# A change to a kernel

A Trainium2 kernel in raw Bass. Each change is traced through the code before it is run; then its result is given, and at the end why.

## The inputs

From the reference program:

~~~python
kernel_name = 'mk_xattn_ffn_d1_seqx_r8_9993b8'
~~~

The reference program's inputs, by name, type and shape:

~~~text
x: float32 [8, 256, 128]
ctx_512: float32 [8, 256, 64]
L0_xattn_Wk: float32 [128, 128]
L0_xattn_bk: float32 [128]
L0_xattn_Wq: float32 [128, 128]
L0_xattn_bq: float32 [128]
L0_xattn_Wv: float32 [128, 128]
L0_xattn_bv: float32 [128]
L0_xattn_Wck: float32 [64, 128]
L0_xattn_bck: float32 [128]
L0_xattn_Wcq: float32 [128, 128]
L0_xattn_bcq: float32 [128]
L0_xattn_Wcv: float32 [64, 128]
L0_xattn_bcv: float32 [128]
L0_xattn_Wp: float32 [128, 128]
L0_xattn_bp: float32 [128]
L0_ffn_w12: float32 [8, 256, 128]
L0_ffn_w3: float32 [8, 128, 128]
L0_ffn_shared_w1: float32 [512, 128]
L0_ffn_shared_w2: float32 [512, 128]
L0_ffn_shared_w3: float32 [128, 512]
L0_ffn_router_w: float32 [8, 128]
L0_ffn_expert_bias: float32 [8]
~~~

## The kernel

This version passes the check below. Parts that the changes do not touch are left out, as marked.

~~~python
from contextlib import ExitStack
import concourse.bass as bass
from concourse import mybir
ALU = mybir.AluOpType
ACT = mybir.ActivationFunctionType
AX_X = mybir.AxisListType.X
F32 = mybir.dt.float32
F32R = mybir.dt.float32r
BF16 = mybir.dt.bfloat16
P = 128
B, T, C = 8, 256, 128
CC = 64
H, D = 16, 8
NT = T // P
GH = 4
NG = H // GH
UNITS = 2 * NG
QUAD = P // GH
EXPERTS, HID, SHARED = 8, 128, 512
CHUNKS = SHARED // HID + EXPERTS
PAIRS = CHUNKS // 2
SHARED_PAIRS = SHARED // HID // 2
SCALE = float(D) ** -0.5
EPS = 1e-5
MASKED = -1e30
COPIES = 3
ONE = COPIES
SLOTS = UNITS
def max_pass(s):
    return ((s + 2) % SLOTS, 0 if s < SLOTS - 2 else 1)
def shift_of(s):
    return ((s + 1) % SLOTS, 0 if s < SLOTS - 1 else 1)
def values_of(s):
    return ((s - 1) % SLOTS, 0 if s > 0 else -1)
def pair_of(s):
# ... lines 36 to 48 stand in the diff
          ("hidden", 2), ("bank_c", "yT"), ("w3", 1), ("hidden", 3), ("bank_c", "out"), ("w3", 2),
          ("warm", 16), ("bank_c", "x2T"), ("w3", 3), ("hidden", 4), ("bank_c", "route"), ("hidden", 5), ("w3", 4)]
         + [(step, i) for k in range(6, 10) for step, i in (("hidden", k), ("w3", k - 1))] + [("w3", 9)])
SETS = 3
WARM_EXP, WARM_MAX, FIRST_WARM = {3: 1, 4: 2}, {}, 1
class Turn:
    def __init__(self, eng, t, loop):
        self.eng, self.t, self.loop, self.known = eng, t, loop, {}
    def has(self, off):
        return self.loop or 0 <= self.t + off < B
    def at(self, t):
        return not self.loop and self.t == t
    def n(self, off, part=1, of=1):
        if not self.loop:
            return of * (self.t + off) + part
        key = (of, of * off + part)
        if key not in self.known:
            self.known[key] = self.eng.snap(self.t * of + (of * off + part))
        return self.known[key]
    def users_before(self, uses, name):
        at = [u[0] for u in uses].index(name)
# ... lines 70 to 77 left out
def wait(eng, sem, n):
    if not isinstance(n, int) or n > 0:
        eng.wait_ge(sem, n)
def wait_apart(eng, sem, n, passed):
    wait(eng, sem, n)
    eng.sem_inc(passed, 1)
# ... lines 84 to 95 left out
def attention_moe_program(nc, x, ctx_in, Wk, bk, Wq, bq, Wv, bv, Wck, bck, Wcq, bcq, Wcv, bcv, Wp, bp,
                          w12, w3, shared_w1, shared_w2, shared_w3, router_w, expert_bias, out):
    with ExitStack() as stack:
        def sb(name, shape, dt=F32):
            return stack.enter_context(nc.sbuf_tensor(name, shape, dt))
        def sem(name):
            return stack.enter_context(nc.semaphore(name))
# ... lines 103 to 105 left out
        later_keys = sb("later_keys", [P, T])
        masked_s = sb("masked_s", [P, GH, T + P])
# ... lines 108 to 110 left out
        earlier = sb("earlier", [P, EXPERTS, EXPERTS])
# ... lines 112 to 124 left out
        router_hi = sb("router_hi", [P, EXPERTS], F32R)
        router_lo = sb("router_lo", [P, EXPERTS], F32R)
        w12_raw = sb("w12_raw", [P, PAIRS, 2, 2, C])
        w12_hi = sb("w12_hi", [P, PAIRS, 2, 2, HID], F32R)
        w12_lo = sb("w12_lo", [P, PAIRS, 2, 2, HID], F32R)
        w3_raw = sb("w3_raw", [P, CHUNKS, HID])
        w3T = sb("w3T", [P, CHUNKS, C])
        xin = sb("xin", [P, NT, C])
        stats1 = sb("stats1", [P, NT, 6])
        mv1 = sb("mv1", [P, NT, 2])
        var1 = sb("var1", [P, NT])
        rstd1 = sb("rstd1", [P, NT])
        xn = sb("xn", [P, NT, C])
        xT = sb("xT", [P, 2, T], F32R)
        cin = sb("cin", [P, NT, C])
        cT = sb("cT", [CC, 2, T], F32R)
        nat = sb("nat", [P, 2, 4, T], F32R)
        qk = sb("qk", [P, UNITS, 2, T], F32R)
        qs = sb("qs", [P, 2, T], F32R)
        vs = sb("vs", [P, 2, NT, H, QUAD])
        shifts = sb("shifts", [P, NT, P])
        probs = [sb(f"probs{i}", [P, GH, 2 * T]) for i in range(2)]
        yT = sb("yT", [P, UNITS, T])
# ... lines 148 to 159 left out
        x2T = sb("x2T", [P, 2, T], F32R)
# ... lines 161 to 171 left out
        S = stack.enter_context(nc.psum_tensor("S", [P, GH, 512], F32))
        A = stack.enter_context(nc.psum_tensor("A", [P, 512], F32))
        Bk = stack.enter_context(nc.psum_tensor("Bk", [P, 512], F32))
# ... lines 175 to 180 left out
        consts = sem("consts")
# ... lines 182 to 186 left out
        router_ready = sem("router_ready")
        raw_T = sem("raw_T")
        raw_hi = sem("raw_hi")
        raw_lo = sem("raw_lo")
        dve_passed = sem("dve_passed")
        pool_passed = sem("pool_passed")
        x_in = sem("x_in")
# ... lines 194 to 196 left out
        scores = [sem(f"scores{u}") for u in range(UNITS)]
        shift_T = [sem(f"shift_T{u}") for u in range(UNITS)]
        placed = [sem(f"placed{u}") for u in range(UNITS)]
        valued = [sem(f"valued{u}") for u in range(UNITS)]
        ffn = [sem(f"ffn{p}") for p in range(PAIRS)]
        exped = [sem(f"exped{u}") for u in range(UNITS)]
        yT_ready = [sem(f"yT_ready{u}") for u in range(UNITS)]
        ffn_th = [sem(f"ffn_th{p}") for p in range(PAIRS)]
        reduced = [sem(f"reduced{u}") for u in range(UNITS)]
        shifted = [sem(f"shifted{u}") for u in range(UNITS)]
        ffn_h1 = [sem(f"ffn_h1{p}") for p in range(PAIRS)]
        hid_ready = [sem(f"hid_ready{p}") for p in range(PAIRS)]
        summed = [sem(f"summed{p}") for p in range(PAIRS)]
        SUM_STEPS = [1] * SHARED_PAIRS + [2 * NT] * (PAIRS - SHARED_PAIRS)
        masked = [sem(f"masked{u}") for u in range(NG)]
        ln1 = sem("ln1")
        rstd1_ready = sem("rstd1_ready")
# ... lines 214 to 252 left out
        def kept(u):
            return 3 * P if u < NG else 4 * P
        RAW_BANKS = PAIRS + CHUNKS // 4
        N_CONSTS = 7
        def raw_banks(s):
            return [s] if s < SLOTS - 1 else list(range(s, RAW_BANKS))
        block = stack.enter_context(nc.Block())
        @block.sync
        def _(sp):
            def load_x(b):
                sp.dma_start(xin[:, :, :], x[b].rearrange("(t p) c -> p t c", p=P)).then_inc(x_in, 16)
# ... lines 264 to 284 left out
            def place(turn, u):
# ... lines 286 to 293 left out
                if turn.has(0):
                    wait(sp, scores[u], turn.n(0, 4, 4))
# ... lines 296 to 298 left out
            def one_turn(turn):
                t = turn.t
                if turn.loop or 0 <= t + 2 < B:
                    wait(sp, ln1, turn.n(1, 6, 6))
# ... lines 303 to 305 left out
                if turn.has(-2):
                    wait(sp, summed[PAIRS - 1], turn.n(-2, SUM_STEPS[-1], SUM_STEPS[-1]))
# ... lines 308 to 320 left out
        def _(pe):
# ... lines 322 to 327 left out
            def raw_bank(i):
                if i == 0:
                    pe.wait_ge(v_ready[0], 1)
                    pe.wait_ge(w_ffn_in, 16 * 12)
                    nc.tensor.transpose(Bk[:, 0:EXPERTS], router_raw[:, :], ident[0:EXPERTS, 0:EXPERTS])
                wait(pe, raw_hi, i)
                wait(pe, raw_lo, min(i, PAIRS))
                for k in range(4):
                    block_ = (w12_raw[:, i, k // 2, k % 2, :] if i < PAIRS else w3_raw[:, 4 * (i - PAIRS) + k, :])
                    mm = nc.tensor.transpose(A[:, k * P:(k + 1) * P], block_, ident[:, :])
                mm.then_inc(raw_T, 1)
            def exp_scores(u, half):
                for j in (2 * half, 2 * half + 1):
                    r = slice(QUAD * j, QUAD * (j + 1))
                    nc.tensor.matmul(S[:, j, 0:T], qk[r, u, 1, 0:P], qs[r, u % 2, :], start=True, stop=True)
                    q0 = P if u < NG else 0
                    mm = nc.tensor.matmul(S[:, j, T:2 * T - q0], qk[r, u, 1, P:T], qs[r, u % 2, q0:T],
                                          start=False, stop=True, skip_group_check=True)
                return mm
            def max_scores(u, half):
                js = (2 * half, 2 * half + 1)
                for j in js:
# ... lines 350 to 354 left out
                    else:
                        for q in range(NT):
                            mm = nc.tensor.matmul(S[:, j, q * T:(q + 1) * T], qk[r, u, 0, q * P:(q + 1) * P],
                                                  qk[r, u, 1, :], start=(q == 0), stop=True,
                                                  skip_group_check=(q > 0))
                return mm
            pe.wait_ge(consts, 1)
# ... lines 362 to 367 left out
                    nc.tensor.matmul(bank[:, 0:T], ident_bf[:, :], causal[:, :].unsqueeze(1).broadcast_to([P, 2, P]),
                                     start=True, stop=True)
            def keep_warm(turn, s, counts):
                if turn.at(0) and s >= 2 or turn.at(1) and s <= 4:
                    bank, n = Bk, FIRST_WARM
                elif turn.loop or turn.t >= 2 or turn.at(1) and s > 5:
                    bank, n = A, counts.get(s, 0)
# ... lines 375 to 392 stand in the diff
                    wait(pe, x2T_hi, turn.n(o))
                    wait(pe, x2T_lo, turn.n(o))
                if w == 0 and p == 0 and turn.at(1):
                    pe.wait_ge(raw_hi, RAW_BANKS)
                    pe.wait_ge(raw_lo, PAIRS)
                if w == 1 and i == 0:
                    if p > 0:
                        wait(pe, summed[p - 1], turn.n(o, SUM_STEPS[p - 1], SUM_STEPS[p - 1]))
                    elif turn.loop or turn.t + o > 0:
                        wait(pe, summed[PAIRS - 1], turn.n(o - 1, SUM_STEPS[-1], SUM_STEPS[-1]))
                bank = pair_banks[i % SETS][w]
                for c in range(2):
                    mm = parts(bank[:, c * T:(c + 1) * T],
                               three(w12_hi[:, p, w, c, :], w12_lo[:, p, w, c, :], x2T[:, 0, :], x2T[:, 1, :]))
                mm.then_inc(ffn[p], 1)
            def shift_rows(turn, s):
                u, o = shift_of(s)
                if turn.has(o):
                    wait(pe, reduced[u], turn.n(o, 2, 2))
                    wait_bank(pe, turn, Y_USES, y_free, f"shift{u}")
                    for qt in range(NT):
# ... lines 414 to 430 stand in the diff
                if turn.has(o):
                    wait_bank(pe, turn, Y_USES, y_free, f"value{u}")
                    wait(pe, exped[u], turn.n(o, 2, 2))
                    if u < NG:
                        wait(pe, masked[u], turn.n(o))
                    kind, g = divmod(u, NG)
                    if g == 0:
                        wait(pe, v_ready[kind], turn.n(o))
                    for kt in range(NT):
                        for j in range(GH):
                            q0 = P * kt if kind == 0 else 0
                            mm = nc.tensor.matmul(Y[QUAD * j:QUAD * (j + 1), q0:T], vs[:, kind, kt, GH * g + j, :],
                                                  probs[u % 2][:, j, kt * T:(kt + 1) * T - q0],
                                                  start=(kt == 0), stop=(kt == NT - 1))
                    mm.then_inc(valued[u], 1)
# ... lines 446 to 460 left out
            def bank_c(turn, use):
# ... lines 462 to 465 left out
                if name == "xT":
                    wait(pe, ln1, turn.n(o, 6, 6))
# ... lines 468 to 515 left out
                elif name.startswith("tokens"):
                    kind, tt = divmod(int(name[-1]), NT)
                    wait(pe, yT_ready[NG * kind + NG - 1], turn.n(o))
                    wait_bank(pe, turn, C_USES, c_free, name)
                    for g in range(NG):
                        mm = nc.tensor.transpose(bank[:, g * P:(g + 1) * P],
                                                 yT[:, NG * kind + g, tt * P:(tt + 1) * P], ident[:, :])
                    mm.then_inc(tokens, 1)
                elif name == "out":
# ... lines 525 to 529 left out
                elif name == "route":
                    wait(pe, x2T_hi, turn.n(o))
                    wait(pe, x2T_lo, turn.n(o))
                    wait_bank(pe, turn, C_USES, c_free, name)
                    for tt in range(NT):
                        hi, lo = (x2T[:, i, tt * P:(tt + 1) * P] for i in range(2))
                        mm = parts(bank[:, tt * EXPERTS:(tt + 1) * EXPERTS],
                                   [(hi, router_hi[:, :]), (lo, router_hi[:, :]), (hi, router_lo[:, :])])
# ... lines 538 to 544 stand in the diff
                        if s not in (0, 2):
# ... lines 546 to 570 stand in the diff
                    if step == "hidden":
                        if 0 < i < SETS:
                            wait(pe, exped[UNITS - 1], turn.n(-1, i, 2))
                        elif i >= SETS:
                            p, o = LAST_PAIRS[i - SETS]
                            wait(pe, summed[p], turn.n(o, SUM_STEPS[p], SUM_STEPS[p]))
                        if i > 0:
                            hidden(turn, LAST_PAIRS[i], 0, i)
                        hidden(turn, LAST_PAIRS[i], 1, i)
                    elif step == "w3":
                        w3_product(turn, LAST_PAIRS[i], i)
                    elif step == "values":
                        values(turn, 0)
                    elif step == "warm":
                        fill(Y, i)
                    else:
                        bank_c(turn, (i, -1))
            turns(pe, one_turn, drain)
        @block.scalar
        def _(act):
# ... lines 591 to 594 left out
            act.dma_start(ebias[:, :], expert_bias.rearrange("(a c) -> a c", a=1).broadcast_to([P, EXPERTS])).then_inc(w_bias_in, 16)
            act.wait_ge(consts, 1)
            nc.scalar.copy(perm[:, :].rearrange("p (q g) -> p q g", g=NG),
                           ident[:, :].rearrange("p (g q) -> p q g", g=NG)).then_inc(perm_ready, 1)
            act.wait_ge(consts_dve, 1)
            nothing = shifts[:, :, :].rearrange("p t q -> p (t q)").unsqueeze(1).broadcast_to([P, UNITS, T])
            nc.scalar.activation(qk[:, :, 1, :], nothing, ACT.Identity, bias=one_row[:, 0:1]).then_inc(qk_filled, 1)
            nc.scalar.copy(qk[:, :, 0, :], nothing).then_inc(qk_filled, 1)
            act.wait_ge(w_bias_in, 16 * 8)
            def from_bank_c(turn, use):
                if use is None or not turn.has(use[1]):
                    return
                name, o = use
                bank = bank_of(turn, name)
                if name == "xT":
                    wait(act, xT_ps, turn.n(o))
                    nc.scalar.copy(xT[:, 0, :], bank[:, 0:T]).then_inc(xT_hi, 1)
                elif name == "yT":
                    wait(act, yT_ps, turn.n(o))
                    nc.scalar.copy(y_sumT[:, :], bank[:, 0:T]).then_inc(yT_sb, 1)
                elif name == "cT":
                    wait(act, cT_ps, turn.n(o))
                    nc.scalar.copy(cT[:, 0, :], bank[0:CC, 0:T]).then_inc(cT_hi, 1)
                elif name == "x2T":
                    wait(act, x2T_ps, turn.n(o))
                    nc.scalar.copy(x2T[:, 0, :], bank[:, 0:T]).then_inc(x2T_hi, 1)
                elif name in ("qk", "qkc"):
                    kind = 0 if name == "qk" else 1
                    if turn.at(-1):
                        act.wait_ge(consts_dve, 3)
                    wait(act, proj_ps[kind], turn.n(o))
                    for i in range(2):
                        nc.scalar.activation(nat[:, kind, 2 * i, :], bank[:, i * T:(i + 1) * T], ACT.Identity,
                                             bias=bias_col[:, 2 * kind + i:2 * kind + i + 1]).then_inc(proj_hi[kind], 1)
                elif name == "route":
                    wait(act, route_ps, turn.n(o))
                    nc.scalar.activation(route_t[:, :, :].rearrange("p t e -> p (t e)"), bank[:, 0:NT * EXPERTS],
                                         ACT.Tanh, scale=0.5).then_inc(route_th, 1)
            def tanh_h1(turn, pair, i=0):
                p, o = pair
                wait(act, ffn[p], turn.n(o, 1, 3))
                nc.scalar.activation(th[i % SETS][:, :], pair_banks[i % SETS][0], ACT.Tanh, scale=0.5).then_inc(ffn_th[p], 1)
            def values(turn, s):
                u, o = values_of(s)
# ... lines 639 to 669 stand in the diff
                    if step == "hidden" and i > 0:
                        tanh_h1(turn, LAST_PAIRS[i], i)
                    elif step == "values":
                        values(turn, 0)
                    elif step == "bank_c":
                        from_bank_c(turn, (i, -1))
            turns(act, one_turn, drain)
        @block.vector
        def _(dve):
            def low_part(dst, src, hi):
                return nc.vector.tensor_tensor(dst, src, hi.bitcast(F32), ALU.subtract)
            def normalise(turn, off, done, base, of, src, stats, mv, dst, rstd_ready, rstd, first):
                if first:
                    for tt in range(NT):
                        nc.vector.bn_stats(stats[:, tt, :], src[:, tt, :]).then_inc(done, 1)
                    for tt in range(NT):
                        wait_apart(dve, done, turn.n(off, base + tt + 1, of), dve_passed)
                        nc.vector.bn_aggr(mv[:, tt, :], stats[:, tt, :]).then_inc(done, 1)
                else:
                    wait(dve, rstd_ready, turn.n(off, 2, 2))
                    for tt in range(NT):
                        nc.vector.tensor_scalar(dst[:, tt, :], src[:, tt, :], mv[:, tt, 0:1], rstd[:, tt:tt + 1],
                                                ALU.subtract, ALU.mult).then_inc(done, 1)
            def from_bank_c(turn, use):
# ... lines 694 to 697 left out
                if name == "xT":
                    wait(dve, xT_hi, turn.n(o))
                    low_part(xT[:, 1, :], bank[:, 0:T], xT[:, 0, :]).then_inc(xT_lo, 1)
                elif name == "cT":
                    wait(dve, cT_hi, turn.n(o))
                    low_part(cT[:, 1, :], bank[0:CC, 0:T], cT[:, 0, :]).then_inc(cT_lo, 1)
                elif name == "x2T":
                    wait(dve, x2T_hi, turn.n(o))
                    low_part(x2T[:, 1, :], bank[:, 0:T], x2T[:, 0, :]).then_inc(x2T_lo, 1)
                elif name in ("qk", "qkc"):
                    kind = 0 if name == "qk" else 1
                    for i in range(2):
                        wait(dve, proj_hi[kind], turn.n(o, 2, 2))
                        nc.vector.scalar_tensor_tensor(
                            out=nat[:, kind, 2 * i + 1, :], in0=bank[:, i * T:(i + 1) * T],
                            scalar=bias_col[:, 2 * kind + i:2 * kind + i + 1], in1=nat[:, kind, 2 * i, :].bitcast(F32),
                            op0=ALU.add, op1=ALU.subtract).then_inc(proj_lo[kind], 1)
                elif name in ("v", "vc"):
                    kind = 0 if name == "v" else 1
                    wait(dve, v_ps[kind], turn.n(o))
                    if not turn.loop and turn.t + o == 0:
                        dve.wait_ge(consts, N_CONSTS)
                    for kt in range(NT):
                        r_ = nc.vector.tensor_tensor(
                            vs[:, kind, kt, :, 0:D], bank[:, kt * P:(kt + 1) * P].rearrange("p (h d) -> p h d", d=D),
                            bias_row[:, kind, :].rearrange("p (h d) -> p h d", d=D), ALU.add)
                    r_.then_inc(v_ready[kind], 1)
# ... lines 725 to 735 left out
                elif name == "out":
                    wait(dve, out_ps, turn.n(o))
                    wait(dve, xresb_ready, turn.n(o))
                    nc.vector.tensor_tensor(x1[:, :, :].rearrange("p t c -> p (t c)"), bank[:, 0:T],
                                            xresb[:, :, :].rearrange("p t c -> p (t c)"), ALU.add).then_inc(ln2, 1)
# ... lines 741 to 748 left out
            def choose(turn, o):
                wait(dve, routed, turn.n(o, 6, 8))
                nc.vector.reduce_sum(rank[:, :, :], above[:, :, :, :], AX_X).then_inc(routed, 1)
# ... lines 752 to 754 left out
            def activate(turn, pair, i=0):
                p, o = pair
                wait(dve, ffn_th[p], turn.n(o))
                nc.vector.scalar_tensor_tensor(out=act1[i % SETS][:, :], in0=th[i % SETS][:, :], scalar=1.0,
                                               in1=pair_banks[i % SETS][0],
                                               op0=ALU.add, op1=ALU.mult).then_inc(ffn_h1[p], 1)
# ... lines 761 to 766 left out
            def add_up(turn, pair, i=0):
# ... lines 768 to 770 left out
                if p < SHARED_PAIRS:
# ... lines 772 to 776 left out
                    nc.vector.tensor_tensor(acc[:, :, :].rearrange("p t c -> p (t c)"), bank[:, 0:T],
                                            before[:, :, :].rearrange("p t c -> p (t c)"),
                                            ALU.add).then_inc(summed[p], 1)
                else:
# ... lines 781 to 785 left out
                    for c in range(2):
                        for tt in range(NT):
# ... lines 788 to 791 left out
                            nc.vector.scalar_tensor_tensor(out=acc[:, tt, :], in0=bank[:, k * P:(k + 1) * P],
                                                           scalar=gates[:, tt, e:e + 1], in1=acc[:, tt, :],
                                                           op0=ALU.mult, op1=ALU.add).then_inc(summed[p], 1)
            def by_place(w):
                return w.rearrange("p a (q g) -> p a q g", g=NG)
            def by_unit(w):
                return w.rearrange("p a (g q) -> p a q g", g=NG)
            first = Turn(dve, 0, False)
            dve.wait_ge(x_in, 16)
            normalise(first, 0, ln1, 0, 6, xin, stats1, mv1, xn, rstd1_ready, rstd1, True)
            dve.wait_ge(consts, 4)
            nc.vector.reduce_sum(one_row[:, :], one_build[:, :], AX_X).then_inc(consts_dve, 1)
            nc.vector.tensor_copy(ident_bf[:, :], ident[:, :]).then_inc(consts_dve, 1)
            normalise(first, 0, ln1, 0, 6, xin, stats1, mv1, xn, rstd1_ready, rstd1, False)
# ... lines 806 to 808 left out
                      (wx_hi[:, 3, :], wx_lo[:, 3, :], wx[:, 3, :]),
                      (wc_hi[:, 1, :], wc_lo[:, 1, :], wc[:, 1, :])]
            for hi, lo, whole in splits:
                nc.vector.tensor_copy(hi, whole).then_inc(w_split, 1)
            dve.wait_ge(w_split, 4)
            for hi, lo, whole in splits:
                nc.vector.tensor_tensor(lo, whole, hi.bitcast(F32), ALU.subtract).then_inc(w_split, 1)
            dve.wait_ge(bias_ps, 1)
# ... lines 817 to 892 stand in the diff
            def drain(turn):
                for step, i in DRAIN:
                    if step == "hidden":
                        activate(turn, LAST_PAIRS[i], i)
                        times_h2(turn, LAST_PAIRS[i], i)
                    elif step == "w3":
                        add_up(turn, LAST_PAIRS[i], i)
                    elif step == "bank_c":
                        if i == "x2T":
                            normalise(turn, -1, ln2, 1, 7, x1, stats2, mv2, x2n, rstd2_ready, rstd2, False)
                        from_bank_c(turn, (i, -1))
                        if i == "route":
                            compare(turn, -1)
                    if (step, i) == ("hidden", 5):
# ... lines 907 to 909 left out
        def _(pool):
            def select(dst, compare, fill, base, pattern, step):
                return nc.gpsimd.affine_select(out=dst, in_=dst, compare_op=compare, fill=fill, base=base,
                                               pattern=pattern, channel_multiplier=step)
            def rstd(turn, off, stats_done, part, of, mv, var, dst, ready):
                wait_apart(pool, stats_done, turn.n(off, part, of), pool_passed)
                nc.gpsimd.tensor_scalar(var[:, :], mv[:, :, 1], EPS, None, ALU.add).then_inc(ready, 1)
                wait(pool, ready, turn.n(off, 1, 2))
                nc.gpsimd.tensor_tensor(dst[:, :], var[:, :], half_power[:, :], ALU.pow).then_inc(ready, 1)
            def route(turn, o, step):
                if step == 0:
                    wait_apart(pool, route_th, turn.n(o), pool_passed)
                    nc.gpsimd.tensor_scalar(score[:, :, :], route_t[:, :, :], 0.5, 0.5, ALU.mult,
                                            ALU.add).then_inc(routed, 1)
                    wait(pool, routed, turn.n(o, 1, 8))
                    nc.gpsimd.tensor_tensor(biased[:, :, :], score[:, :, :],
                                            ebias[:, :].unsqueeze(1).broadcast_to([P, NT, EXPERTS]),
                                            ALU.add).then_inc(routed, 1)
                else:
                    wait(pool, routed, turn.n(o, 4, 8))
                    nc.gpsimd.tensor_tensor(tied[:, :, :, :], tied[:, :, :, :],
                                            earlier[:, :, :].unsqueeze(1).broadcast_to([P, NT, EXPERTS, EXPERTS]),
                                            ALU.mult).then_inc(routed, 1)
                    wait(pool, routed, turn.n(o, 5, 8))
                    nc.gpsimd.tensor_tensor(above[:, :, :, :], above[:, :, :, :], tied[:, :, :, :],
                                            ALU.add).then_inc(routed, 1)
# ... lines 936 to 939 left out
            nc.gpsimd.memset(later_keys[:, :], 0.0).then_inc(built, 1)
            nc.gpsimd.memset(cin[:, :, CC:C], 0.0).then_inc(built, 1)
            nc.gpsimd.memset(shifts[:, :, :], 0.0).then_inc(built, 1)
            pool.wait_ge(built, 1)
            select(ident[:, :], ALU.not_equal, 1.0, 0, [[-1, P]], 1).then_inc(consts, 1)
            pool.wait_ge(built, 6)
            select(one_build[:, :], ALU.not_equal, 1.0, -ONE, [[-QUAD, GH]], 1).then_inc(consts, 1)
            select(causal[:, :], ALU.is_ge, MASKED, 0, [[-1, P]], 1).then_inc(consts, 1)
            nc.gpsimd.memset(half_power[:, :], -0.5).then_inc(consts, 1)
            pool.wait_ge(consts, 4)
            rstd(Turn(pool, 0, False), 0, ln1, 4, 6, mv1, var1, rstd1, rstd1_ready)
            select(later_keys[:, P:T], ALU.is_ge, MASKED, 0, [[-1, P]], 1).then_inc(consts, 1)
# ... lines 952 to 954 left out
            nc.gpsimd.memset(vs[:, :, :, :, D:D + 1], 1.0).then_inc(consts, 1)
            select(earlier[:, :, :], ALU.is_gt, 0.0, 0, [[1, EXPERTS], [-1, EXPERTS]], 0).then_inc(consts, 1)
            pool.wait_ge(w_bias_in, 16 * 8)
            def one_turn(turn):
                for s in range(SLOTS):
                    if s == 3 and turn.has(-1):
                        rstd(turn, -1, ln2, 5, 7, mv2, var2, rstd2, rstd2_ready)
                    if s < NG and turn.has(0):
                        wait_apart(pool, exped[s], turn.n(0, 2, 2), pool_passed)
                        diag = probs[s % 2][:, :, :].rearrange("p h (b q) -> p h b q", b=2)[:, :, :, 0:P]
                        select(diag, ALU.is_ge, 0.0, 0, [[0, GH], [0, 2], [1, P]], -1).then_inc(masked[s], 1)
                    if s == 1 and turn.has(-1):
                        wait(pool, normed, turn.n(-1, 4, 4))
                        nc.gpsimd.tensor_tensor(y_sum[:, :, :], y_tok[:, 0], y_tok[:, 1], ALU.add).then_inc(y_summed, 1)
                        wait(pool, xres_in, turn.n(-1, 16, 16))
# ... lines 970 to 982 stand in the diff
        'L0_xattn_bp', 'L0_ffn_w12', 'L0_ffn_w3', 'L0_ffn_shared_w1', 'L0_ffn_shared_w2', 'L0_ffn_shared_w3',
        'L0_ffn_router_w', 'L0_ffn_expert_bias']
_OUT = (B, T, C)
def kernel(**inputs):
    import numpy as _np
    import concourse.bacc as _bacc
    from concourse import mybir as _mybir
# ... lines 990 to 1000 left out
~~~

## The check

Each version is built for the chip and then run in the instruction-level simulator with its race detector on. The run must end, and the outputs must be finite and agree with the reference within bounds. A version can fail by a data race, a semaphore race, a deadlock, NaN or inf, wrong values, a read of memory that it has not written, or a refusal by the build. The simulator fills memory that was never written with NaN and refuses most reads of bytes that still belong to an earlier tile.

## Change 1, to the kernel above

~~~diff
--- before.py
+++ after.py
@@ -36,13 +36,13 @@
     return {5: (0, -1), 6: (1, -1), 0: (2, -2), 1: (3, -2), 2: (4, -2), 3: (5, -2)}.get(s)
 def h1_of(s):
     return {4: (0, -1), 5: None, 7: (2, -1), 0: None}.get(s, pair_of(s))
-EARLY = [("xT", 1), ("tokens3", -1), ("yT", -1), ("vc", 0), None, ("v", 1), ("qkc", 1), ("tokens0", 0)]
-LATE = [("tokens2", -1), ("qk", 1), ("out", -1), ("x2T", -1), ("cT", 1), ("route", -1), None, ("tokens1", 0)]
+EARLY = [("xT", 1), ("tokens3", -1), ("yT", -1), ("vc", 0), ("cT", 1), ("v", 1), ("qkc", 1), ("tokens0", 0)]
+LATE = [("tokens2", -1), ("qk", 1), ("out", -1), ("x2T", -1), None, ("route", -1), None, ("tokens1", 0)]
 C_USES = [use for s in range(SLOTS)
           for use in (EARLY[s], LATE[s]) if use]
 FIRST_USES = [name for name, off in C_USES if off == 1]
 Y_USES = [use for s in range(SLOTS)
-          for use in ((f"shift{shift_of(s)[0]}", shift_of(s)[1]), (f"value{values_of(s)[0]}", values_of(s)[1]))]
+          for use in ((f"shift{shift_of(s)[0]}", shift_of(s)[1]), (f"value{values_of(s)[0]}", values_of(s)[1]))[::1 if pair_of(s) else -1]]
 LAST_PAIRS = ([(p, -2) for p in sorted(pair_of(s)[0] for s in range(SLOTS) if pair_of(s) and pair_of(s)[1] == -2)]
               + [(p, -1) for p in range(PAIRS)])
 DRAIN = ([("values", 0), ("hidden", 0), ("bank_c", "tokens2"), ("hidden", 1), ("bank_c", "tokens3"), ("w3", 0),
@@ -375,18 +375,17 @@
                 else:
                     return
                 fill(bank, n)
-            def exp_pass(turn, s):
+            def exp_pass(turn, s, half):
                 if turn.has(0):
-                    for half in range(2):
-                        if half == 0:
-                            wait(pe, shifted[s], turn.n(0))
-                        keep_warm(turn, s, WARM_EXP)
-                        un, on = shift_of(s)
-                        if turn.has(on):
-                            wait(pe, reduced[un], turn.n(on, half + 1, 2))
-                        else:
-                            wait(pe, exped[s - 1], turn.n(0, half + 1, 2))
-                        exp_scores(s, half).then_inc(scores[s], 1)
+                    if half == 0:
+                        wait(pe, shifted[s], turn.n(0))
+                    keep_warm(turn, s, WARM_EXP)
+                    un, on = shift_of(s)
+                    if turn.has(on):
+                        wait(pe, reduced[un], turn.n(on, half + 1, 2))
+                    else:
+                        wait(pe, exped[s - 1], turn.n(0, half + 1, 2))
+                    exp_scores(s, half).then_inc(scores[s], 1)
             def hidden(turn, pair, w, i=0):
                 p, o = pair
                 if w == 0 and p == 0:
@@ -414,17 +413,24 @@
                         mm = nc.tensor.transpose(Y[:, qt * P:(qt + 1) * P], shifts[:, qt, :], ident[:, :])
                     mm.then_inc(shift_T[u], 1)
             def maxima(turn, s, half):
-                u, o = max_pass(s)
+                u, o = shift_of(s) if half else max_pass(s)
                 if turn.has(o):
                     if half == 0:
                         wait(pe, placed[u], turn.n(o, 16 * COPIES, 16 * COPIES))
                         if turn.at(-1) and u == 0:
                             pe.wait_ge(consts_dve, 2)
                     keep_warm(turn, s, WARM_MAX)
-                    if turn.has(0):
-                        wait(pe, exped[s], turn.n(0, half + 1, 2))
-                    elif u > 0:
-                        wait(pe, reduced[u - 1], turn.n(o, half + 1, 2))
+                    if half == 0:
+                        if turn.has(0):
+                            wait(pe, exped[s], turn.n(0, 1, 2))
+                        elif u > 0:
+                            wait(pe, reduced[u - 1], turn.n(o, 1, 2))
+                    elif s > 0 and turn.has(0):
+                        wait(pe, exped[s - 1], turn.n(0, 2, 2))
+                    elif s == 0 and turn.has(-1):
+                        wait(pe, exped[UNITS - 1], turn.n(-1, 2, 2))
+                    elif s == 0:
+                        wait(pe, reduced[0], turn.n(0, 2, 2))
                     max_scores(u, half).then_inc(scores[u], 1)
             def values(turn, s):
                 u, o = values_of(s)
@@ -538,7 +544,8 @@
                     mm.then_inc(route_ps, 1)
             def one_turn(turn):
                 for s in range(SLOTS):
-                    exp_pass(turn, s)
+                    exp_pass(turn, s, 0)
+                    maxima(turn, s, 1)
                     if pair_of(s):
                         if h1_of(s) and turn.has(h1_of(s)[1]):
                             hidden(turn, h1_of(s), 0)
@@ -546,25 +553,29 @@
                             bank_c(turn, EARLY[s])
                         if turn.has(pair_of(s)[1]):
                             hidden(turn, pair_of(s), 1)
-                        if s in (0, 2):
+                        if s == 0:
                             bank_c(turn, EARLY[s])
+                        if turn.at(0):
+                            for i in raw_banks(s):
+                                raw_bank(i)
                         shift_rows(turn, s)
-                        for half in range(2):
-                            maxima(turn, s, half)
+                        if s == 2:
+                            bank_c(turn, EARLY[s])
+                    else:
+                        values(turn, s)
+                        if turn.has(h1_of(s)[1]):
+                            hidden(turn, h1_of(s), 0)
+                        if turn.at(0):
+                            for i in raw_banks(s):
+                                raw_bank(i)
+                        shift_rows(turn, s)
+                        bank_c(turn, EARLY[s])
+                    maxima(turn, s, 0)
+                    exp_pass(turn, s, 1)
+                    if pair_of(s):
                         values(turn, s)
                         if turn.has(pair_of(s)[1]):
                             w3_product(turn, pair_of(s))
-                    else:
-                        shift_rows(turn, s)
-                        maxima(turn, s, 0)
-                        if turn.has(h1_of(s)[1]):
-                            hidden(turn, h1_of(s), 0)
-                        bank_c(turn, EARLY[s])
-                        maxima(turn, s, 1)
-                        values(turn, s)
-                    if turn.at(0):
-                        for i in raw_banks(s):
-                            raw_bank(i)
                     bank_c(turn, LATE[s])
             def drain(turn):
                 for step, i in DRAIN:
@@ -639,31 +650,41 @@
                 if turn.has(o):
                     wait(act, valued[u], turn.n(o))
                     nc.scalar.copy(yT[:, u, :], Y[:, :]).then_inc(yT_ready[u], 1)
+            def exponential(turn, s, half):
+                if turn.has(0):
+                    hs = slice(2 * half, 2 * half + 2)
+                    wait(act, scores[s], turn.n(0, 3 + half, 4))
+                    if half == 0:
+                        v, o = values_of(s - 1) if s > 0 else (SLOTS - 2, -1)
+                        wait(act, valued[v], turn.n(o if s != 1 else -1))
+                    nc.scalar.activation(probs[s % 2][:, hs, 0:kept(s)], S[:, hs, 0:kept(s)], ACT.Exp,
+                                         scale=SCALE).then_inc(exped[s], 1)
+            def raw_weights(i):
+                act.wait_ge(raw_T, i + 1)
+                if i == 0:
+                    nc.scalar.copy(router_hi[:, :], Bk[:, 0:EXPERTS]).then_inc(router_ready, 1)
+                if i < PAIRS:
+                    nc.scalar.copy(w12_hi[:, i].rearrange("p a b i -> p (a b i)"), A[:, :]).then_inc(raw_hi, 1)
+                else:
+                    k = 4 * (i - PAIRS)
+                    nc.scalar.mul(w3T[:, k:k + 4, :].rearrange("p k i -> p (k i)"), A[:, :], 0.5).then_inc(raw_hi, 1)
             def one_turn(turn):
                 for s in range(SLOTS):
-                    if turn.has(0):
-                        for half in range(2):
-                            hs = slice(2 * half, 2 * half + 2)
-                            wait(act, scores[s], turn.n(0, 3 + half, 4))
-                            if half == 0:
-                                v, o = values_of(s - 1) if s > 0 else (SLOTS - 2, -1)
-                                wait(act, valued[v], turn.n(o if s != 1 else -1))
-                            nc.scalar.activation(probs[s % 2][:, hs, 0:kept(s)], S[:, hs, 0:kept(s)], ACT.Exp,
-                                                 scale=SCALE).then_inc(exped[s], 1)
+                    exponential(turn, s, 0)
+                    if not pair_of(s):
+                        values(turn, s)
                     if h1_of(s) and turn.has(h1_of(s)[1]):
                         tanh_h1(turn, h1_of(s))
-                    from_bank_c(turn, EARLY[s])
-                    values(turn, s)
+                    if pair_of(s) and s != 2:
+                        from_bank_c(turn, EARLY[s])
                     if turn.at(0):
                         for i in raw_banks(s):
-                            act.wait_ge(raw_T, i + 1)
-                            if i == 0:
-                                nc.scalar.copy(router_hi[:, :], Bk[:, 0:EXPERTS]).then_inc(router_ready, 1)
-                            if i < PAIRS:
-                                nc.scalar.copy(w12_hi[:, i].rearrange("p a b i -> p (a b i)"), A[:, :]).then_inc(raw_hi, 1)
-                            else:
-                                k = 4 * (i - PAIRS)
-                                nc.scalar.mul(w3T[:, k:k + 4, :].rearrange("p k i -> p (k i)"), A[:, :], 0.5).then_inc(raw_hi, 1)
+                            raw_weights(i)
+                    if not pair_of(s) or s == 2:
+                        from_bank_c(turn, EARLY[s])
+                    exponential(turn, s, 1)
+                    if pair_of(s):
+                        values(turn, s)
                     from_bank_c(turn, LATE[s])
             def drain(turn):
                 for step, i in DRAIN:
@@ -817,76 +838,81 @@
             nc.vector.tensor_copy(bias_col[:, :], Y[:, 0:4]).then_inc(consts_dve, 1)
             dve.wait_ge(consts_dve, 3)
             dve.wait_ge(w_bias_in, 16 * 8)
+            def reduce_half(turn, s, half):
+                u, o = shift_of(s) if half else max_pass(s)
+                if not turn.has(o):
+                    return
+                hs = slice(2 * half, 2 * half + 2)
+                if u < NG:
+                    wait_apart(dve, scores[u], turn.n(o, half + 1, 4), dve_passed)
+                else:
+                    wait(dve, scores[u], turn.n(o, half + 1, 4))
+                if turn.at(-1) and u == 0 and half == 0:
+                    dve.wait_ge(consts, 5)
+                dst = shifts[:, :, :].rearrange("p q (j r) -> p q j r", r=QUAD)[:, :, hs, ONE]
+                if u < NG:
+                    for k in range(2):
+                        for q in (1, 0):
+                            keys = T if q else P
+                            j = 2 * half + k
+                            r_ = nc.vector.tensor_tensor_reduce(
+                                out=masked_s[:, j, T - q * T:T - q * T + keys], in0=S[:, j, T - q * T:T - q * T + keys],
+                                in1=later_keys[:, T - keys:T], scale=1.0, scalar=MASKED,
+                                op0=ALU.add, op1=ALU.max, accum_out=dst[:, q, k:k + 1])
+                    r_.then_inc(reduced[u], 1)
+                else:
+                    nc.vector.tensor_reduce(dst.rearrange("p q j -> p j q"),
+                                            S[:, hs, :].rearrange("p j (q k) -> p j q k", q=NT),
+                                            AX_X, ALU.max).then_inc(reduced[u], 1)
+            def raw_low_part(i):
+                dve.wait_ge(raw_hi, i + 1)
+                if i == 0:
+                    low_part(router_lo[:, :], Bk[:, 0:EXPERTS], router_hi[:, :])
+                low_part(w12_lo[:, i].rearrange("p a b i -> p (a b i)"), A[:, :],
+                         w12_hi[:, i].rearrange("p a b i -> p (a b i)")).then_inc(raw_lo, 1)
             def one_turn(turn):
                 for s in range(SLOTS):
-                    late = EARLY[s] and EARLY[s][0] in ("xT", "qkc", "tokens0")
-                    if not late:
+                    pr = pair_of(s)
+                    here = pr and turn.has(pr[1])
+                    reduce_half(turn, s, 1)
+                    if s in (3, 5):
                         from_bank_c(turn, EARLY[s])
-                    pr = pair_of(s)
-                    if s == 6 and turn.has(2):
-                        wait(dve, x_in, turn.n(2, 16, 16))
-                        normalise(turn, 2, ln1, 0, 6, xin, stats1, mv1, xn, rstd1_ready, rstd1, True)
                     if s == 6 and turn.has(-1):
                         compare(turn, -1)
-                    if pr and turn.has(pr[1]):
+                    if here:
                         activate(turn, pr)
+                    if s == 1:
+                        from_bank_c(turn, EARLY[s])
+                    if s == 2:
+                        from_bank_c(turn, LATE[1])
                     u, o = shift_of(s)
                     if turn.has(o):
                         wait(dve, shift_T[u], turn.n(o))
                         nc.vector.tensor_tensor(qs[:, u % 2, :], qk[:, u, 0, :].bitcast(F32), Y[:, :],
                                                 ALU.subtract).then_inc(shifted[u], 1)
-                    if pr and turn.has(pr[1]):
+                    if here:
                         times_h2(turn, pr)
-                    if late and s not in (6, 7):
+                    if s in (0, 7):
                         from_bank_c(turn, EARLY[s])
                     if s == 3 and turn.has(-1):
                         normalise(turn, -1, ln2, 1, 7, x1, stats2, mv2, x2n, rstd2_ready, rstd2, False)
-                    u, o = max_pass(s)
-                    if turn.has(o):
-                        for half in range(2):
-                            if s == 7 and half == 1:
-                                from_bank_c(turn, EARLY[s])
-                            hs = slice(2 * half, 2 * half + 2)
-                            if u < NG:
-                                wait_apart(dve, scores[u], turn.n(o, half + 1, 4), dve_passed)
-                            else:
-                                wait(dve, scores[u], turn.n(o, half + 1, 4))
-                            if turn.at(-1) and u == 0 and half == 0:
-                                dve.wait_ge(consts, 5)
-                            dst = shifts[:, :, :].rearrange("p q (j r) -> p q j r", r=QUAD)[:, :, hs, ONE]
-                            if u < NG:
-                                for k in range(2):
-                                    for q in (1, 0):
-                                        keys = T if q else P
-                                        j = 2 * half + k
-                                        r_ = nc.vector.tensor_tensor_reduce(
-                                            out=masked_s[:, j, T - q * T:T - q * T + keys], in0=S[:, j, T - q * T:T - q * T + keys],
-                                            in1=later_keys[:, T - keys:T], scale=1.0, scalar=MASKED,
-                                            op0=ALU.add, op1=ALU.max, accum_out=dst[:, q, k:k + 1])
-                                r_.then_inc(reduced[u], 1)
-                            else:
-                                nc.vector.tensor_reduce(dst.rearrange("p q j -> p j q"),
-                                                        S[:, hs, :].rearrange("p j (q k) -> p j q k", q=NT),
-                                                        AX_X, ALU.max).then_inc(reduced[u], 1)
-                    elif s == 7:
+                    reduce_half(turn, s, 0)
+                    if s in (4, 6):
                         from_bank_c(turn, EARLY[s])
-                    if s == 6:
-                        from_bank_c(turn, EARLY[s])
+                    if s == 4 and turn.has(2):
+                        wait(dve, x_in, turn.n(2, 16, 16))
+                        normalise(turn, 2, ln1, 0, 6, xin, stats1, mv1, xn, rstd1_ready, rstd1, True)
                     if s == 3:
                         from_bank_c(turn, LATE[s])
-                    if pr and turn.has(pr[1]):
+                    if here:
                         add_up(turn, pr)
                     if turn.at(0):
                         for i in [i for i in raw_banks(s) if i < PAIRS]:
-                            dve.wait_ge(raw_hi, i + 1)
-                            if i == 0:
-                                low_part(router_lo[:, :], Bk[:, 0:EXPERTS], router_hi[:, :])
-                            low_part(w12_lo[:, i].rearrange("p a b i -> p (a b i)"), A[:, :],
-                                     w12_hi[:, i].rearrange("p a b i -> p (a b i)")).then_inc(raw_lo, 1)
-                    if s == 7 and turn.has(2):
+                            raw_low_part(i)
+                    if s == 5 and turn.has(2):
                         wait(dve, xT_ps, turn.n(1))
                         normalise(turn, 2, ln1, 0, 6, xin, stats1, mv1, xn, rstd1_ready, rstd1, False)
-                    if s != 3:
+                    if s not in (1, 3):
                         from_bank_c(turn, LATE[s])
                     if s == 7 and turn.has(-1):
                         choose(turn, -1)
@@ -970,13 +996,11 @@
                         for tt in range(NT):
                             r_ = nc.gpsimd.tensor_tensor(xresb[:, tt, :], xres[:, tt, :], bias_row[:, 2, :], ALU.add)
                         r_.then_inc(xresb_ready, 1)
-                    if s == 6:
-                        if turn.has(-1):
-                            route(turn, -1, 0)
-                        if turn.has(2):
-                            rstd(turn, 2, ln1, 4, 6, mv1, var1, rstd1, rstd1_ready)
-                        if turn.has(-1):
-                            route(turn, -1, 1)
+                    if s == 5 and turn.has(2):
+                        rstd(turn, 2, ln1, 4, 6, mv1, var1, rstd1, rstd1_ready)
+                    if s == 6 and turn.has(-1):
+                        route(turn, -1, 0)
+                        route(turn, -1, 1)
             turns(pool, one_turn)
 _INS = ['x', 'ctx_512', 'L0_xattn_Wk', 'L0_xattn_bk', 'L0_xattn_Wq', 'L0_xattn_bq', 'L0_xattn_Wv', 'L0_xattn_bv',
         'L0_xattn_Wck', 'L0_xattn_bck', 'L0_xattn_Wcq', 'L0_xattn_bcq', 'L0_xattn_Wcv', 'L0_xattn_bcv', 'L0_xattn_Wp',
~~~

### Trace

1. The hunks, in order.
 - Tables: `cT` goes from `LATE[4]` to `EARLY[4]`; `Y_USES` is reversed in slots without a pair.
 - PE `exp_pass`: takes one `half` per call; touches `S`, `shifted`, `reduced`, `exped`, and `keep_warm`.
 - PE `maxima`: half 1 now serves `shift_of(s)`; waits on `exped` and `reduced` change.
 - PE `one_turn`: new order of passes, `hidden`, raw banks, shift, values.
 - ACT: `exponential` split by half, `raw_weights` factored out, values moved.
 - DVE: `reduce_half` and `raw_low_part` factored out; `EARLY`/`LATE` handlers and layer norm moved.
 - Pool: `rstd` for `ln1` goes from slot 6 to slot 5.

2. Tables. Does `C_USES` change? It is built `EARLY[s], LATE[s]` per slot; slot 4 held only `cT` before and still does, so the list is identical. `pair_of` is None in slots 4 and 7. There PE now runs `values` and then `shift_rows`, which matches the reversed `Y_USES`. Closed.

3. Score banks. `S` has four banks; half 0 is banks 0-1, half 1 banks 2-3. In slot 2:
 - `exp_pass(2,0)` waits `reduced[3]` part 1, the read of banks 0-1.
 - `maxima(2,1)` writes unit 3 to banks 2-3 after `exped[1]` part 2.
 - `maxima(2,0)` writes unit 4 to banks 0-1 after `exped[2]` part 1.
 - `exp_pass(2,1)` waits `reduced[3]` part 2.

 Every overwrite follows its reader. For a unit u, `scores[u]` rises in slots u-2, u-1, u, u, which fits waits 1, 2, 3, 4.

4. Edges. On turn -1, slot 6 writes unit 0 half 0 with no earlier occupant; slot 7 half 1 writes unit 0 to fresh banks; slot 7 half 0 writes unit 1 after `reduced[0]` part 1. Turn 0 slot 0 half 1 takes `wait(pe, reduced[0], turn.n(0, 2, 2))`. On turn 7 slot 7, where no next unit exists, `exp_pass` waits `exped[6]`. All are covered.

5. `shifts`. Can `reduce_half(s,0)` for unit s+2 overwrite rows still being transposed for unit s+1? DVE waits `shift_T[u]` earlier in the same slot, so no.

6. Deadlock. ACT's `exponential(s,1)` needs `exp_pass(s,1)`, which needs `reduced[s+1]` part 2. That is DVE's first work of the slot, fed by `maxima(s,1)`, which PE issues second. For layer norm, DVE's statistics in slot 4 feed Pool in slot 5, then DVE's normalise at the end of slot 5, whose `xT_ps` was raised in slot 0. The raw chain is one bank per slot, with [7, 8] in slot 7, and PE waits on ACT and DVE work of earlier slots or ACT's own chain and, for bank 0, on `w_ffn_in`. No cycle in the printed lines.

7. `keep_warm`. It is not edited, but its position in the stream is. The old code called both halves of `exp_pass` at the top of a slot, before any `hidden`. Now half 1 comes after `hidden`, the shift and `maxima(s,0)`. `WARM_EXP = {3: 1, 4: 2}` is unchanged, and for `turn.t >= 2` the target is `bank, n = A, counts.get(s, 0)`. A fill is `nc.tensor.matmul(bank[:, 0:T], ident_bf..., causal..., start=True)`, a real overwrite of columns 0-255. What lives in `A` at that point?

8. Owner of `A`. The assignment of `pair_banks` is among the omitted lines, but the space is tight. `S` takes four banks, `A` and `Bk` one each, and `Y` another; PSUM has eight, as the Trainium skill states. Each `pair_banks` entry is written over `c * T:(c + 1) * T` for c = 0, 1, a full 512-column bank, and a set has two. Sets 1 and 2 wait on `exped[UNITS - 1]` in the drain, so they lie in `S`. With `Y` and the bank-c bank also live, set 0 fits only as `A` and `Bk`. That agrees with warm fills using `Bk` until turn 1 slot 4, just before the first `hidden(..., 1)` in slot 5. It also agrees with the old fills of `A` before slot 4's `hidden`. If instead `A` were a rotating bank-c bank, the fill in slot 3 would follow the write of `vc`, with the same kind of exposure.

9. Turn 2, slot 3, pair (5, -2), by hand. PE: `exp_pass(3,0)` waits `shifted[3]`, which DVE raises after slot 2's `activate`, so the first fill of `A` is safe. Then `hidden((5,-2), 0)` writes `A` and raises `ffn[5]`. Next come `hidden` w=1 (waits `summed[4]`), `shift_rows` (waits `reduced[4]` part 2 and the Y bank), and `maxima(3,0)` (waits `placed[5]`, `exped[3]` part 1). Then `exp_pass(3,1)` calls `keep_warm`, which fills `A` before its `wait(pe, reduced[un], ...)`.

10. Is a read of `A` finished by then? ACT runs `exponential(3,0)`, which raises `exped[3]` to part 1, and only afterwards `tanh_h1`, which reads `pair_banks[0][0]`. DVE raises `reduced[4]` part 2 and only afterwards runs `from_bank_c(EARLY[3])` and `activate`, which reads it too. No PE wait between `hidden` and the fill covers `ffn_th[5]`, `ffn_h1[5]`, or `shifted[4]`. The fill is therefore unordered with two reads of its bank. The Trainium skill says TensorE and another engine on one bank and quadrant collide, and that hardware does not arbitrate.

11. Slot 4, same turn. `hidden((0,-1), 0)` writes `A`; then `exp_pass(4,1)` fills it twice. ACT's `tanh_h1` follows `exponential(4,0)` with nothing holding PE. DVE's `activate` for that pair is in slot 5, after `scores[6]` part 2, so it reads the mask values for certain. Thus wrong values would also follow, if the run got that far.

12. Remaining places. Set 0 for `hidden` w=0 in the other slots relies on `shifted[s]`, which DVE still raises after `activate`; intact. `qk` from bank c is now freed in DVE slot 2 ahead of the shift, and PE needs that bank only after slot 2's `shift_rows`; closed. Fills of `Bk` on turns 0-1 come after `raw_bank(1)` has waited `raw_lo` 1; closed.

13. Weighing. The displaced warm fill into `A` is met from turn 2 slot 3 on, unordered with the ACT and DVE reads. The race detector should report it before any comparison of values. The overwrite in slot 4 ranks second. The remaining doubt is the unprinted bank assignment.

Verdict before the run: it fails with a data race (chance of passing: 10 in 100).

### Result

The version failed with a data race.

~~~text
PsumBankConflict: PSUM bank conflict (core 0): PE WRITE(A) and the earlier Activation READ(A) both use PSUM bank 4, partitions 0-31, and nothing orders them: the earlier instruction is Activation instruction #109 and engine PE is only synchronized with Activation instructions through #108.
Prior Instruction I-3207 : ACT Activation wait:S[ffn5]>=R[Activation_tmp_3179] out=[dt.float32@th0_set:[[512, 128], [1, 512]]] in=[dt.float32@A_set:[[512, 128], [1, 512]], 0, 0.5, 0] func=ActivationFunctionType.Tanh  update:S[ffn_th5]++1
Current Instruction I-1518 :  PE Matmult out=[dt.float32@A_set:[[512, 128], [1, 256]]] in=[dt.bfloat16@causal_set:[[128, 128], [0, 2], [1, 128]], dt.bfloat16@ident_bf_set:[[128, 128], [1, 128]]] start_tensor_calc=True stop_tensor_calc=True tile_size=(128, 128) tile_position=(0, 0) 
~~~

## Trying a fix

Steps 9 and 10 found this fault. I-1518 is the PE fill of `A` in `exp_pass(3,1)`; I-3207 is `tanh_h1` behind `ffn5`, Activation instruction #109, while PE is synchronized only through #108. Step 11 names the same slip in slot 4.

~~~diff
--- before.py
+++ after.py
@@ -51,5 +51,5 @@
          + [(step, i) for k in range(6, 10) for step, i in (("hidden", k), ("w3", k - 1))] + [("w3", 9)])
 SETS = 3
-WARM_EXP, WARM_MAX, FIRST_WARM = {3: 1, 4: 2}, {}, 1
+WARM_EXP, WARM_MAX, FIRST_WARM = {3: 2, 4: 4}, {}, 1
 class Turn:
     def __init__(self, eng, t, loop):
@@ -380,5 +380,6 @@
                     if half == 0:
                         wait(pe, shifted[s], turn.n(0))
-                    keep_warm(turn, s, WARM_EXP)
+                    if half == 0 or turn.at(0) or turn.at(1):
+                        keep_warm(turn, s, WARM_EXP)
                     un, on = shift_of(s)
                     if turn.has(on):
~~~

From turn 2 on, every fill of `A` now stands at half 0, behind `shifted[s]`, which DVE raises after the preceding `activate`, and before the slot's `hidden`. Doubled counts keep the number of fills; turns 0 and 1 keep theirs in `Bk`. No semaphore count moves. The remaining risk is a second fault later in the loop or in the drain, which the run had not reached; earlier turns already exercised most of the order. Chance of passing: 85 in 100.

The patched version passed the check.

The run confirms that no fill of `A` remains unordered with its readers, though the patched version was not run on a chip. The patch cures the fault and adds no wait. It gives up the fills between the halves in slots 3 and 4 from turn 2 on; doubled counts put them at the slot head. Turns 0 and 1 keep their `Bk` fills at both halves.

## Why change 1 failed

The deciding rule is in the Trainium skill's PSUM page: accesses by two engines to one bank and quadrant must be ordered by software. Before the change both calls of `keep_warm` in `exp_pass` stood at the slot head, behind `shifted[s]` and ahead of that slot's `hidden`. By that page a chip does not arbitrate: accesses that meet raise an error, and the reads mostly return wrong data. A fill that came first without meeting the reads would still leave them mask values in columns 0 to 255 in place of the product. The failing version was not run on a chip.

The trace in hindsight. Steps 7, 9 and 10 decided it and hold: the unedited `keep_warm` moved behind `hidden`, and `exped[3]` part 1 stops short of the Tanh. Step 9 passes over `bank_c` for `vc` between the two `hidden` calls, some of whose waits are left out; the message shows that none of them reaches the Tanh.

Step 8 inferred set 0, whose assignment is left out. The result settles that `A` is bank 4 and is read by `tanh_h1` for pair 5; that `Bk` is the other half remains inferred. Step 12's closing on the `qk` bank rested on the unprinted `bank_of`; the patched version, which keeps that order, shows no fault there.

The DVE read in step 10 and the slot 4 values in step 11 are not named by the message. The patched version has neither fault, since from turn 2 on half 1 no longer fills `A`.

To carry over. When a pass is split and one part is moved later in an engine's stream, list every helper it still calls, here a dummy matmul into a shared PSUM bank, and check that the waits before its new place cover the readers of what was written there in between.
